# A change to a kernel

A Trainium2 kernel in raw Bass. Each change is traced through the code before it is run; then its result is given, and at the end why.

## The inputs

From the reference program:

~~~python
kernel_name = 'mk_gnn_resnorm_d1_gnn_r8_4e3f2a'
~~~

The reference program's inputs, by name, type and shape:

~~~text
x: float32 [1250, 768]
src: int32 [20000]
dst: int32 [20000]
L0_gnn_W1: float32 [768, 2048]
L0_gnn_att_src1: float32 [4, 512]
L0_gnn_att_dst1: float32 [4, 512]
L0_gnn_b1: float32 [2048]
L0_gnn_W2: float32 [2048, 768]
L0_gnn_att_src2: float32 [1, 768]
L0_gnn_att_dst2: float32 [1, 768]
L0_gnn_b2: float32 [768]
~~~

## The kernel

This version passes the check below. Parts that the changes do not touch are left out, as marked.

~~~python
from contextlib import ExitStack
import concourse.bass as bass
from concourse import mybir
F32 = mybir.dt.float32
F32R = mybir.dt.float32r
BF16 = mybir.dt.bfloat16
U16 = mybir.dt.uint16
I32 = mybir.dt.int32
ALU = mybir.AluOpType
ACT = mybir.ActivationFunctionType
AX = mybir.AxisListType
RMAX = bass.bass_isa.ReduceOp.max
N = 1250
E = 20000
B = 125
NB = N // B
PAIRS = E // (2 * B)
D = 768
H = 4
HC = 512
KD = D // 128
# ... lines 22 to 26 left out
DH = D // 2
SLOPE = 0.2
UP = 1 / SLOPE - 1
EPS = 1e-5
MASKED = -1.0e30
BANK = 512
BB = 4
CW = BB * B
TCH = [(0, BB), (BB, 2 * BB), (2 * BB, NB)]
SLOTS = E // B
# ... lines 37 to 43 stand in the diff
WD = (42, 42, 41)
WS = (0, 42, 84)
NW = 3 * NB
WM = 10 * 42
LG = 8
LV, LA = 16, 4
WQ = 4
TR = 3
# ... lines 52 to 58 stand in the diff
NG = 2 * H
CHUNKS = NG * NB
PR = 3
ER = 2
MR = 3
# ... lines 64 to 70 left out
RP = ((0, 112), (112, B))
RS = 16 * len(RP)
# ... lines 73 to 87 left out
def gat_kernel(nc, x, src, dst, W1, as1, ad1, b1, W2, as2, ad2, b2, out):
# ... lines 89 to 91 left out
    nb_d = nc.dram_tensor("mask_scratch", (NB, B, N), BF16, kind="Internal").ap()
    s2_d = nc.dram_tensor("score2_scratch", (NB, B), F32, kind="Internal").ap()
    hid_d = nc.dram_tensor("hidden_scratch", (N, HID), F32, kind="Internal").ap()
    with ExitStack() as ctx:
        def sem(name):
            return ctx.enter_context(nc.semaphore(name))
        cursor = [((nc.sbuf_base + 31) // 32) * 32]
        top = [cursor[0]]
        def sb(name, shape, dt):
            size = 1
            cursor[0] = (cursor[0] + 31) // 32 * 32
            for s in shape[1:]:
                size *= s
            size *= {F32: 4, F32R: 4, I32: 4, BF16: 2, U16: 2}[dt]
            t = nc.alloc_sbuf_tensor_at(name, shape, dt, offset=cursor[0])
            cursor[0] += ((size + 31) // 32) * 32
            top[0] = max(top[0], cursor[0])
            return t
        C = sb("counts", [B, NB, N], U16)
        ident = sb("ident", [128, 128], F32)
# ... lines 112 to 114 left out
        al = sb("al", [B, 2 * H, NB], F32)
        zero = sb("zero", [B, 1], F32)
        one = sb("one", [B, 1], F32)
        s_up = sb("s_up", [B, H, NB], F32)
        s_sl = sb("s_sl", [B, H, NB], F32)
# ... lines 120 to 137 left out
        w1raw = sb("w1raw", [128, KD, HC], F32)
        cursor[0] = base0
        xall = sb("xall", [B, NB, D], F32)
        cursor[0] = base0 + 3 * KD * HC * 4
        hx_at = cursor[0]
        hx = sb("hx", [B, NB, HC + ONES], F32R)
        hlo = sb("hlo", [B, NB, HC], F32R)
        base1 = cursor[0]
        cursor[0] = hx_at
# ... lines 147 to 177 stand in the diff
        xr_at = cursor[0]
        xr = sb("xr", [128, XR, 2, KD * B], F32R)
        b1row = sb("b1row", [B, HID], F32)
        vbuf_at = cursor[0]
        vbuf = sb("vbuf", [B, GT, HC], F32)
        ebuf = sb("ebuf", [B, ER, HC], F32)
        assert cursor[0] <= base_attr
        cursor[0] = base_attr + N * 4
        srow = sb("srow", [B, N], F32)
        junk = sb("junk", [B, N], BF16)
        nbm = sb("nbm", [B, MR, N], BF16)
        drow = sb("drow", [B, N], F32)
        grow = sb("grow", [B, N], F32)
        pbuf = sb("pbuf", [B, PR, GN], F32)
        cursor[0] = prologue_end
        ring = sb("ring", [B, 2, G, WM], BF16)
# ... lines 194 to 200 stand in the diff
        wtab = sb("wtab", [PAIRS, NW + 3], F32)
        slotid = sb("slotid", [PAIRS, 2, 2], F32)
        dmm = sb("dmm", [PAIRS, 2, 2], F32)
        hit = sb("hit", [PAIRS, 3, 2, NW], F32)
        key4 = sb("key4", [PAIRS, 2, 2, NW], F32)
        key = sb("key", [PAIRS, 2, NW], F32)
        kred = sb("kred", [2 * NW, 1], F32)
# ... lines 208 to 214 stand in the diff
        w2raw = sb("w2raw", [128, 6, D], F32)
        assert cursor[0] <= vbuf_at - HID * 4 + HC * 4
        w2late = sb("w2late", [128, 2, D], F32)
        cursor[0] = base0 + 2 * KC * D * 4
        h2f = sb("h2f", [B, NB, D], F32)
        arow2_at = cursor[0]
        tail_at = max(base_attr, arow2_at + 2 * 2 * GN * 4 + 64)
        cursor[0] = tail_at
# ... lines 223 to 227 left out
        cursor[0] = colid_at
        junk2 = sb("junk2", [B, N4], BF16)
        nbm2 = [sb("nbm2_0", [B, N4], BF16)]
        cursor[0] = base0 + 2 * KC * D * 4 + (NB - 1) * D * 4
        nbm2 += [sb(f"nbm2_{i}", [B, N4], BF16) for i in range(1, M2)]
        assert cursor[0] <= arow2_at
        cursor[0] = arow2_at + 4 * N + 24
        nbp = [sb("nbp0", [B, NB, QW], BF16)]
        assert cursor[0] <= tail_at
        cursor[0] = tail_at
        nbp.append(sb("nbp1", [B, NB, QW], BF16))
        cursor[0] = tail_at + HID * 4
        nbp.append(sb("nbp2", [B, NB, QW], BF16))
        cursor[0] = tail_at + 6 * N * 2
# ... lines 242 to 245 left out
        cursor[0] = tail_at
# ... lines 247 to 249 left out
        cursor[0] = arow2_at
        arow2 = sb("arow2", [B, N], F32)
        cursor[0] = tail_at + 6 * N * 2 + 4 * N + 4 * PR * GN + 4 * 3 * D + 192
        PT2 = [sb("PT2_2", [B, 2, GN], F32R)]
        cursor[0] = arow2_at
        PT2 += [sb(f"PT2_{i}", [B, 2, GN], F32R) for i in range(2)]
        assert cursor[0] <= tail_at
        cursor[0] = base0
        h2x = sb("h2x", [B, NB, D + ONES], F32R)
        h2lo = sb("h2lo", [B, NB, D], F32R)
        PT2 = [sb(f"PT2_{i}", [B, 2, GN], F32R) for i in range(3, PR2)] + PT2
        assert cursor[0] <= base0 + 2 * KC * D * 4
        y = h2f
        assert top[0] <= nc.sbuf_usable_end, (top[0], nc.sbuf_usable_end)
        PS = ctx.enter_context(nc.psum_tensor("ps", [128, 8, BANK], F32))
        ld_dst = sem("ld_dst")
# ... lines 266 to 279 stand in the diff
        ld_nbp = [sem(f"ld_nbp{i}") for i in range(QP)]
        ld_srow = sem("ld_srow")
        ld_drow = [sem(f"ld_drow{i}") for i in range(2)]
# ... lines 283 to 289 left out
        consts = sem("consts")
        consts_v = sem("consts_v")
        edges_f = sem("edges_f")
        ecol_ps = sem("ecol_ps")
# ... lines 294 to 297 left out
        keys_row = sem("keys_row")
        ekeys = sem("ekeys")
# ... lines 300 to 303 left out
        win_done = sem("win_done")
        strip_done = sem("strip_done")
        ct_ps = sem("ct_ps")
        ranges = sem("ranges")
        xt_ps = sem("xt_ps")
        xt_hi = sem("xt_hi")
        xt_lo = sem("xt_lo")
        w1_hi = sem("w1_hi")
        w1_lo = sem("w1_lo")
        h_hi = sem("h_hi")
        h_lo = sem("h_lo")
        mk_done = sem("mk_done")
# ... lines 316 to 322 stand in the diff
        tab_done = sem("tab_done")
        oh_free = sem("oh_free")
        rows_ps = sem("rows_ps")
# ... lines 326 to 333 stand in the diff
        m_neg = sem("m_neg")
        m_sb = sem("m_sb")
        g_done = sem("g_done")
        gbc_ps = sem("gbc_ps")
        gbc_sb = sem("gbc_sb")
# ... lines 339 to 346 left out
        up_sb = sem("up_sb")
# ... lines 348 to 381 left out
        def count_bank(s, c):
            return PS[0:B, 2 + 3 * s + c, 0:(TCH[c][1] - TCH[c][0]) * B]
# ... lines 384 to 452 left out
        def act_relu(act, c):
# ... lines 454 to 456 left out
            src, bias = (drow, s_up[:, h, b:b + 1]) if h < H else (drow2, s2_up[:, b:b + 1])
# ... lines 458 to 473 left out
        def act_exp(act, c):
            h, g, b = chunk_of(c)
            act.wait_ge(e_done, c + 1)
            bias = s_sl[:, h, b:b + 1] if h < H else s2_sl[:, b:b + 1]
            act.activation(pslot(c), pslot(c), ACT.Exp, scale=SLOPE, bias=bias).then_inc(p_done, 1)
        def dve_counts(dve, c):
            h, g, b = chunk_of(c)
            dve.wait_ge(p_done, c + 1)
            dve.scalar_tensor_tensor(pslot(c), pslot(c), 1.0, C[:, b, g * GN:(g + 1) * GN], ALU.min, ALU.mult).then_inc(pc_done, 1)
        def act_hi(act, c):
# ... lines 484 to 488 left out
            act.activation(hi_slot(c), pslot(c), ACT.Copy).then_inc(pt_hi, 1)
        def dve_lo(dve, c):
            dve.wait_ge(pt_hi, c + 1)
            dve.tensor_tensor(lo_slot(c), pslot(c), hi_slot(c).bitcast(F32), ALU.subtract).then_inc(pt_lo, 1)
        def dve_shift(dve, h, dcol):
            lo, hi = h * NB, (h + 1) * NB
            dve.wait_ge(mx_done if h < H else mx_all, hi if h < H else QP)
            dve.scalar_tensor_tensor(mneg[:, lo:hi], mx[:, lo:hi], -1.0, dcol, ALU.mult, ALU.subtract).then_inc(m_neg, 1)
            dve.wait_ge(m_neg, h + 1)
            dve.scalar_tensor_tensor(negm[:, lo:hi], mneg[:, lo:hi], SLOPE, mneg[:, lo:hi], ALU.mult, ALU.min).then_inc(m_sb, 1)
            dve.wait_ge(m_sb, h + 1)
            dve.scalar_tensor_tensor(gcol[:, lo:hi], negm[:, lo:hi], 1 / SLOPE, dcol, ALU.mult, ALU.add).then_inc(g_done, 1)
        @block.sync
# ... lines 502 to 507 stand in the diff
                                 .rearrange("(b p) d -> p b d", p=B)[lo:hi, :, :]).then_inc(ld_x[i], 16)
# ... lines 509 to 540 stand in the diff
                return row.rearrange("(o n) -> o n", o=1).broadcast_to([count, row.shape[0]])
            def load_drow(h, g):
                if h > 0:
                    sp.wait_ge(z_done, 2 * NB * (h - 1) + NB * (g + 1))
                for lo, hi in RP:
                    sp.dma_start(drow[lo:hi, g * GN:(g + 1) * GN], spread_row(rows_d[H + h, g * GN:(g + 1) * GN], hi - lo)
                                 ).then_inc(ld_drow[g], 16)
            def load_grow(h, g):
                sp.wait_ge(e_done, 2 * NB * (h - 1) + NB * (g + 1))
                for lo, hi in RP:
                    sp.dma_start(grow[lo:hi, g * GN:(g + 1) * GN],
                                 spread_row(g_d[h].rearrange("b p -> (b p)")[g * GN:(g + 1) * GN], hi - lo)).then_inc(ld_grow[g], 16)
            def store_shift(h):
                sp.wait_ge(g_done, h + 1)
                for lo, hi in RP:
                    sp.dma_start(g_d[h].rearrange("b p -> p b")[lo:hi, :], gcol[lo:hi, h * NB:(h + 1) * NB],
# ... lines 557 to 563 stand in the diff
                u = NB * (h - 1) + j
                if u >= XR:
                    sp.wait_ge(mk_done, NB + u - XR + 1)
                sp.dma_start(xr[:, u % XR, :, :].bitcast(F32), xT_d[j]).then_inc(ld_xr[u % XR], 16)
            def store_hid(n):
                h, j = n // NB, n % NB
                sp.wait_ge(hid_done, n + 1)
                for lo, hi in RP:
                    sp.dma_start(hid_d[j * B + lo:j * B + hi, h * HC:(h + 1) * HC], vbuf[lo:hi, n % GT, :]).then_inc(hid_stored[n % GT], 16)
# ... lines 573 to 576 left out
            def load_hb(b):
                all_stored(sp, b)
                if b >= 2:
# ... lines 580 to 597 stand in the diff
                load_srow(h + 1)
                for b in range(MR):
                    load_nb(h + 1, b)
# ... lines 601 to 606 left out
                if h + 2 < H:
                    sp.wait_ge(w1_lo, KD * (h + 2))
# ... lines 609 to 709 left out
            sp.wait_ge(out_stored, RS * (NB + 1))
        @block.gpsimd
        def _(pool):
            pool.memset(ident[:], 0.0).then_inc(consts, 1)
            pool.iota(colid[:], [[1, N]], base=0, channel_multiplier=0).then_inc(consts, 1)
            pool.memset(zero[:], 0.0)
            pool.memset(one[:], 1.0).then_inc(consts, 1)
            pool.iota(wtab[:], [[B, NB + 1], [WD[0], 3]], base=0, channel_multiplier=0,
                      allow_small_or_imprecise_dtypes=True).then_inc(consts, 1)
            pool.iota(slotid[:, 0, :], [[1, 2]], base=1, channel_multiplier=2,
                      allow_small_or_imprecise_dtypes=True).then_inc(consts, 1)
            pool.iota(slotid[:, 1, :], [[-1, 2]], base=SLOTS, channel_multiplier=-2,
                      allow_small_or_imprecise_dtypes=True).then_inc(consts, 1)
            pool.wait_ge(consts, 6)
# ... lines 724 to 729 stand in the diff
                                   W1hi[:, bass.ds(k, 1), :].bitcast(F32), ALU.subtract).then_inc(w1_lo, 1)
            def split_w2(c):
                pool.wait_ge(w2_hi, c + 1)
                pool.tensor_tensor(W2p[:, c, 1, :], w2_raw(c), W2p[:, c, 0, :].bitcast(F32), ALU.subtract
                                   ).then_inc(w2_lo_p, 1)
            for k in range(KD):
                split_w1(0, k)
# ... lines 737 to 752 left out
            def add_bias(n):
                pool.wait_ge(ld_xres[n % GT], RS * (n // GT + 1))
                pool.tensor_tensor(xres[n % GT][:], xres[n % GT][:], b2row[:], ALU.add).then_inc(xb_done, 1)
# ... lines 756 to 781 left out
        def _(act):
            def split_xT(j):
                act.wait_ge(xt_ps, j + 1)
# ... lines 785 to 787 left out
            def split_w1(k, h=0):
                act.activation(W1hi[:, k, :], w1raw[:, k, :], ACT.Copy).then_inc(w1_hi, 1)
            def split_h(u):
                act.wait_ge(mk_done, u + 1)
                act.activation(hx[:, u % NB, 0:HC], make_bank(u), ACT.Copy).then_inc(h_hi, 1)
            def slot_ones(g):
# ... lines 794 to 798 left out
                act.activation(oh_lo[:, lo:lo + LG, :], oh_lo[:, lo:lo + LG, :], ACT.Relu, scale=-1.0, bias=one[:]).then_inc(lo_made, 1)
            def shift_table(w):
                if w >= TR:
                    act.wait_ge(win_done, w - TR + 1)
                act.activation(table[:, w % TR, 0:win_cols(w)].rearrange("p (c n) -> p c n", c=NB), tab0[:, :, 0:WD[w % 3]], ACT.Copy,
                               bias=float(win_base(w))).then_inc(tab_done, 1)
            def strip_out(w):
                act.wait_ge(win_done, w + 1)
                act.activation(C[:, :, win_base(w):win_base(w) + WD[w % 3]], win_bank(w).rearrange("p (c n) -> p c n", c=NB), ACT.Copy
# ... lines 808 to 871 stand in the diff
                    act.wait_ge(hid_done, n - ER + 1)
                act.activation(ebuf[:, n % ER, :], vbuf[:, n % GT, :], ACT.Relu, scale=-1.0).then_inc(neg_done, 1)
                act.wait_ge(neg_done, n + 1)
                act.activation(ebuf[:, n % ER, :], ebuf[:, n % ER, :], ACT.Exp, scale=-1.0).then_inc(ex_done, 1)
# ... lines 876 to 882 left out
            def split_w2(c):
                act.wait_ge(ld_w2[c % W2F], 16 * (c // W2F + 1))
                act.activation(W2p[:, c, 0, :], w2_raw(c), ACT.Copy).then_inc(w2_hi, 1)
            for c in range(CHUNKS):
# ... lines 887 to 892 left out
                if g == 0 and 3 <= b < 3 + KD:
                    if h + 1 < H:
                        if b == 3:
                            act.wait_ge(ld_w1, 16 * (h + 2))
# ... lines 897 to 975 left out
        def _(dve):
# ... lines 977 to 996 left out
            dve.tensor_tensor(hit[:, 1, :, :], per_slot(wtab[:, 0:NW]), per_window(dmm[:, 1, :]), ALU.is_le).then_inc(plan, 1)
            dve.wait_ge(plan, 3)
            dve.tensor_tensor(hit[:, 2, :, :], hit[:, 0, :, :], hit[:, 1, :, :], ALU.mult).then_inc(plan, 1)
# ... lines 1000 to 1005 left out
            dve.wait_ge(ecol_ps, 1)
# ... lines 1007 to 1009 left out
            dve.tensor_scalar(hi_e, src_e, 1.0 / B, (1 - B) / (2 * B), ALU.mult, ALU.add).then_inc(ecol_sb, 1)
            dve.wait_ge(ecol_sb, 1)
            dve.tensor_scalar(hi_e, hi_e, 1.5 * 2.0 ** 23, None, ALU.add).then_inc(ecol_sb, 1)
            dve.wait_ge(ecol_sb, 2)
            dve.tensor_scalar(hi_e, hi_e, -1.5 * 2.0 ** 23, None, ALU.add).then_inc(ecol_sb, 1)
            dve.wait_ge(ecol_sb, 3)
            dve.scalar_tensor_tensor(elo[:, 0:SLOTS].rearrange("p (n u) -> p n u", u=2), hi_e, -float(B), src_e, ALU.mult, ALU.add
                                     ).then_inc(ekeys, 1)
            dve.scalar_tensor_tensor(ekey[:, 0:SLOTS].rearrange("p (n u) -> p n u", u=2), hi_e, float(N), dst_e, ALU.mult, ALU.add
                                     ).then_inc(ekeys, 1)
            dve.wait_ge(consts, 7)
            dve.tensor_copy(ident_b[:], ident[:]).then_inc(consts_v, 1)
            dve.wait_ge(keys_ps, 1)
            dve.tensor_reduce(kred[:], PS[0:2 * NW, 6, 0:PAIRS], AX.X, ALU.max).then_inc(keys_red, 1)
# ... lines 1024 to 1030 stand in the diff
                dve.tensor_scalar(rng_f[:, 0, 0:NW], row[:, 0, :], float(SLOTS - 1), None, ALU.min).then_inc(plan, 1)
                dve.wait_ge(plan, 8)
                dve.tensor_scalar(row[:, 1, :], row[:, 1, :], 1.0, 1.0 / G, ALU.max, ALU.mult).then_inc(plan, 1)
                dve.wait_ge(plan, 9)
                dve.tensor_scalar(row[:, 1, :], row[:, 1, :], (G - 1) / (2 * G), 1.5 * 2.0 ** 23, ALU.add, ALU.add).then_inc(plan, 1)
                dve.wait_ge(plan, 10)
                dve.tensor_scalar(rng_f[:, 1, 0:NW], row[:, 1, :], -1.5 * 2.0 ** 23, None, ALU.add).then_inc(plan, 1)
                dve.wait_ge(plan, 11)
                dve.tensor_tensor_scan(row[:, 2, :], ones1[:], rng_f[:, 1, 0:NW], 0.0, ALU.mult, ALU.add).then_inc(plan, 1)
                dve.wait_ge(plan, 12)
                dve.tensor_tensor(rng_f[:, 2, 0:NW], row[:, 2, :], rng_f[:, 1, 0:NW], ALU.subtract).then_inc(plan, 1)
# ... lines 1042 to 1044 left out
            dve.wait_ge(ekeys, 2)
# ... lines 1046 to 1051 left out
            def split_xT(j):
# ... lines 1053 to 1055 left out
                dve.tensor_tensor(xa[:, 1, 4:KD, j, :], PS[:, 7, 0:2 * B].rearrange("p (k n) -> p k n", k=2),
                                  xa[:, 0, 4:KD, j, :].bitcast(F32), ALU.subtract).then_inc(xt_lo, 1)
            def split_h(u):
                dve.wait_ge(h_hi, u + 1)
                dve.tensor_tensor(hlo[:, u % NB, :], make_bank(u), hx[:, u % NB, 0:HC].bitcast(F32), ALU.subtract).then_inc(h_lo, 1)
            def strip_of(b):
                dve.wait_ge(strip_done, 3 * b + 3)
# ... lines 1063 to 1080 stand in the diff
                    dve.wait_ge(win_done, w - 1)
                with dve.Fori(0, count) as i:
                    later = (i + 31) // 32
                    dve.wait_ge(oh_free, before * later + i + 1)
                    for v in range(G):
                        oh = dve.tensor_scalar(ring[:, w % 2, v, 0:win_cols(w)], table[:, w % TR, 0:win_cols(w)],
                                               ekey[:, bass.ds(at_slot(first, i, v), 1)], None, ALU.is_equal)
# ... lines 1088 to 1090 left out
            for w in range(NW):
                if w % WQ == 0:
                    plans = windows_plan(mybir.EngineType.DVE, w // WQ)
                one_hots(w, *plans[w % WQ])
                if XW <= w < XW + NB:
# ... lines 1096 to 1126 stand in the diff
                lo, hi = ((0, 2), (2, GT))[part]
                n = GT * q
                dve.wait_ge(ag, ag_block(q, hi - 1))
                first = lo * BANK + in_bank(lo) - 1
                step = BANK + in_bank(1) - in_bank(0)
                sums = PS[0:B, :, :].rearrange("p k n -> p (k n)")[:, first:first + (hi - lo - 1) * step + 1:step]
                dve.tensor_scalar(deps[:, n + lo:n + hi], sums, 1e-16, None, ALU.add).then_inc(d_eps, 1)
# ... lines 1134 to 1136 left out
            def evict(q, t):
                h, n = q // 2, GT * q + t
                if q > 0:
                    dve.wait_ge(hid_stored[t], RS * q)
                s = SPLIT[t]
                dve.scalar_tensor_tensor(vbuf[:, t, 0:s], acc_small(t), rden[:, n:n + 1], b1row[:, h * HC:h * HC + s], ALU.mult, ALU.add)
                dve.scalar_tensor_tensor(vbuf[:, t, s:HC], acc_big(t)[:, 0:HC - s], rden[:, n:n + 1], b1row[:, h * HC + s:(h + 1) * HC],
                                         ALU.mult, ALU.add).then_inc(v_done, 1)
# ... lines 1145 to 1160 left out
                    evict(q, t)
            for c in range(CHUNKS):
                h, g, b = chunk_of(c)
# ... lines 1164 to 1173 stand in the diff
                    if g == 1 and 3 <= b < 3 + GT:
                        maxima(h + 1, 2 * (b - 3))
                        maxima(h + 1, 2 * (b - 3) + 1)
                    if (g, b) == (1, 2 + GT):
                        dve_shift(dve, h + 1, al[:, H + h + 1, :])
                if g == 1 and h + 1 < H and b >= 3:
                    split_h(NB * (h + 1) + b - 3)
            def lo_w2(c):
                dve.wait_ge(w2_hi, c + 1)
                dve.tensor_tensor(W2p[:, c, 1, :], w2_raw(c), W2p[:, c, 0, :].bitcast(F32), ALU.subtract).then_inc(w2_lo, 1)
# ... lines 1184 to 1197 left out
            dve.wait_ge(ld_a2, 2 * RS)
            def scores2(b):
# ... lines 1200 to 1202 left out
                for v in range(2):
                    dve.scalar_tensor_tensor(a2junk[:, v, :], h2f[:, b, :], 1.0, a2row[:, v, :], ALU.mult, ALU.mult,
                                             accum_out=al2[:, v, b:b + 1]).then_inc(al2_done, 1)
# ... lines 1206 to 1263 left out
            def evict2(n):
# ... lines 1265 to 1267 left out
                last = parts[-1][0]
# ... lines 1269 to 1290 left out
            def norm(n):
                if n < NB - 1:
# ... lines 1293 to 1295 left out
                    for a in range(2):
                        last = dve.bn_stats(bnst[:, n, a, :], y[:, n, a * DH:(a + 1) * DH])
# ... lines 1298 to 1335 left out
        def _(pe):
            pe.wait_ge(consts, 7)
            pe.wait_ge(edges_f, 2)
# ... lines 1339 to 1350 stand in the diff
                if j >= 1:
                    pe.wait_ge(xt_lo, j)
                for k in range(KD):
                    t = pe.transpose(PS[:, 6 + k // 4, (k % 4) * B:(k % 4 + 1) * B],
                                     xall[:, j, k * 128:(k + 1) * 128],
                                     ident[0:B, 0:B])
                t.then_inc(xt_ps, 1)
            def products(dst, parts, start, stop, shared=False):
                (ahi, alo), (bhi, blo) = parts
                n = blo.shape[1]
                pe.matmul(dst, ahi, bhi, start=start, stop=False, skip_group_check=shared)
                pe.matmul(dst[:, 0:n], ahi, blo, start=False, stop=False, skip_group_check=shared)
                return pe.matmul(dst, alo, bhi, start=False, stop=stop, skip_group_check=shared)
            def h_block(j):
                if j == 0:
# ... lines 1366 to 1372 stand in the diff
                    t = products(make_bank(j), ((xa[:, 0, k, j, :], xa[:, 1, k, j, :]),
                                                (W1hi[:, k, :], W1lo[:, k, :])),
                                 k == 0, k == KD - 1)
                t.then_inc(mk_done, 1)
            def window(w, first, count, before):
                b, t0, n = w // 3, WS[w % 3], WD[w % 3]
                if w >= WRING:
                    pe.wait_ge(strip_done, w - WRING + 1)
# ... lines 1381 to 1391 left out
                pe.matmul(win_bank(w)[:, b * n:(b + 1) * n], ident_b[0:B, 0:B], ident_b[0:B, t0:t0 + n],
                          start=False, stop=True, skip_group_check=True).then_inc(win_done, 1)
            def transpose_counts(b):
                pe.wait_ge(strip16, b + 1)
                if b >= 1:
                    pe.wait_ge(nbs_done, b)
                for c in range(NB):
                    t = pe.matmul(PS[0:B, 3 + c // BB, (c % BB) * B:(c % BB + 1) * B], strip[:, c, :], ident_b[0:B, 0:B],
                                  start=True, stop=True)
# ... lines 1401 to 1408 stand in the diff
                t.then_inc(rows_ps, 1)
            def spread(col, place, lo=0, hi=NB):
                for b in range(lo, hi):
                    bank, at = place(b)
                    t = pe.matmul(PS[0:B, bank, at:at + B], col(b).broadcast_to([B, B]), ident[0:B, 0:B], start=True, stop=True)
                return t
            def four_from(bank):
                return lambda b: (bank + b // BB, b % BB * B)
# ... lines 1417 to 1419 left out
            pe.wait_ge(lo_pad, 2)
            pe.wait_ge(lo_made, LA)
            for w in range(NW):
# ... lines 1423 to 1453 stand in the diff
                b, half = n // 2, n % 2
                if half == 0:
                    pe.wait_ge(ld_hb[b % 2], RS * (b // 2 + 1))
# ... lines 1457 to 1462 left out
            def chunk(c):
# ... lines 1464 to 1474 left out
                for t in range(-1, GT):
# ... lines 1476 to 1479 left out
                    if t >= 0:
                        last = piece(t, False)
# ... lines 1482 to 1501 left out
            def mm_half(n):
                b, half = n // 2, n % 2
# ... lines 1504 to 1546 left out
            for c in range(NB):
                pe.wait_ge(pt_lo, CHUNKS + c + 1)
                pe.wait_ge(h2_lo, c + 1)
                for u, order in enumerate(ORDER2):
                    for t, i, first in order:
                        last = piece2(c, t, i, first)
                    if c == NB - 1 or u == GT - 1:
                        last.then_inc(ag2, 1)
            for t in range(GT):
                pe.wait_ge(y_b, (2, 3, GT, GT, GT + 1)[t])
                if t < GT - 1:
                    for b in range(NB):
                        if t == 0:
                            pe.wait_ge(pt_lo, CHUNKS + NB + b + 1)
                        for i in range(2):
                            last = piece2(NB + b, t, i, True)
                    last.then_inc(ag2, 1)
                else:
                    for i in (1, 0):
                        for b in range(NB):
                            last = piece2(NB + b, t, i, True)
# ... lines 1568 to 1585 left out
~~~

## The check

Each version is built for the chip and then run in the instruction-level simulator with its race detector on. The run must end, and the outputs must be finite and agree with the reference within bounds. A version can fail by a data race, a semaphore race, a deadlock, NaN or inf, wrong values, a read of memory that it has not written, or a refusal by the build. The simulator fills memory that was never written with NaN and refuses most reads of bytes that still belong to an earlier tile.

## Change 1, to the kernel above

~~~diff
--- before.py
+++ after.py
@@ -37,7 +37,6 @@
 G = 7
 GF = 3
 HB = 8
-FH = 2
 PADS = SLOTS + G - 1
 XA0 = 576
 STEPS = -(-SLOTS // G)
@@ -52,7 +51,10 @@
 WRING = 3
 XL = 2
 XP = 112
-XW = 2
+XW = 11
+FS = 10
+FU = 16
+WROW = 21
 XR = 3
 GT = NB // 2
 GN = GT * B
@@ -147,31 +149,30 @@
         oh_lo = sb("oh_lo", [B, PADS, B], BF16)
         assert cursor[0] <= base1 + XA0
         cursor[0] = base1
-        wa_f = sb("wa_f", [128, KD, 2 * H], F32)
+        cursor[0] += 192
         wahi = sb("wahi", [128, KD, 2 * H], F32R)
         walo = sb("walo", [128, KD, 2 * H], F32R)
         assert cursor[0] <= base1 + XA0
+        cursor[0] = base1 + XA0
+        w1f = sb("w1f", [128, H, KD, HC], F32)
         cursor[0] = base1 + XA0
         xa = sb("xa", [128, 2, KD, NB, B], F32R)
         base_attr = cursor[0]
         rows = sb("rows", [2 * H, N], F32)
         cursor[0] = base_attr
-        cursor[0] = base_attr + 2 * H * HC * 4 + 3 * 32 * KD * 2 + 2 * HC * 2
+        cursor[0] = base_attr + 2 * (N * 4 + 24) + 2528 + 2 * N * 2
+        nbs = [sb("nbs1", [B, N], BF16)]
+        table_at = cursor[0]
         table = sb("table", [B, TR, WM], U16)
         tab0 = sb("tab0", [B, NB, WD[0]], U16)
-        strip_at = cursor[0]
         strip = sb("strip", [B, NB, B], BF16)
-        nbs = sb("nbs", [B, N], BF16)
+        nbs.insert(0, sb("nbs0", [B, N], BF16))
         prologue_end = cursor[0]
         cursor[0] = base_attr
         dst_i = sb("dst_i", [PAIRS, 2, B], I32)
         src_i = sb("src_i", [PAIRS, 2, B], I32)
         dst_f = sb("dst_f", [PAIRS, 2, B], F32)
         src_f = sb("src_f", [PAIRS, 2, B], F32)
-        cursor[0] = base_attr
-        attr = sb("attr", [128, 2 * H, HC], F32)
-        junk_w = sb("junk_w", [128, 2, HC], BF16)
-        assert cursor[0] <= strip_at
         cursor[0] = base1
         PThi = sb("PThi", [B, PR, GN], F32R)
         PTlo = sb("PTlo", [B, PR, GN], F32R)
@@ -194,7 +195,6 @@
         zcols = sb("zcols", [B, WM], BF16)
         ekey = sb("ekey", [B, PADS], F32)
         elo = sb("elo", [B, PADS], F32)
-        ehi = sb("ehi", [B, SLOTS], F32)
         rng_i = sb("rng_i", [1, NW // WQ + 1, 4, WQ], U16)
         edge_end = cursor[0]
         cursor[0] = base_attr + 4 * 1024
@@ -208,7 +208,12 @@
         ones1 = sb("ones1", [1, NW], F32)
         row = sb("row", [1, 3, NW], F32)
         rng_f = sb("rng_f", [1, 4, (NW // WQ + 1) * WQ], F32)
-        assert cursor[0] <= prologue_end
+        an = sb("an", [2 * FU, 128], F32)
+        acz = sb("acz", [128, FU, 2 * H], F32)
+        wT = sb("wT", [128, 2, D], F32)
+        warow = sb("warow", [2 * H, D], F32)
+        ehi = sb("ehi", [B, SLOTS], F32)
+        assert cursor[0] <= table_at
         cursor[0] = base0
         W2p = sb("W2p", [128, KC, 2, D], F32R)
         cursor[0] = xr_at
@@ -266,14 +271,14 @@
         ld_src = sem("ld_src")
         ld_x = [sem(f"ld_x{i}") for i in range(NB // XL)]
         ld_w1 = sem("ld_w1")
-        ld_att = sem("ld_att")
-        ld_wk = [sem(f"ld_wk{i}") for i in range(3)]
+        ld_an = sem("ld_an")
+        ld_wf = [sem(f"ld_wf{i}") for i in range(2)]
         xT_stored = sem("xT_stored")
         ld_b1 = sem("ld_b1")
         ld_xr = [sem(f"ld_xr{i}") for i in range(XR)]
         hid_stored = [sem(f"hid_stored{i}") for i in range(GT)]
         rows_stored = sem("rows_stored")
-        nb_stored = sem("nb_stored")
+        nb_stored = [sem(f"nb_stored{i}") for i in range(2)]
         g_stored = sem("g_stored")
         ld_nb = [sem(f"ld_nb{i}") for i in range(MR)]
         ld_nb2 = [sem(f"ld_nb2{i}") for i in range(M2)]
@@ -316,7 +321,12 @@
         hx_one = sem("hx_one")
         strip16 = sem("strip16")
         nbs_done = sem("nbs_done")
-        wa_done = sem("wa_done")
+        acz_done = sem("acz_done")
+        wt_ps = sem("wt_ps")
+        wt_sb = sem("wt_sb")
+        wrow_ps = sem("wrow_ps")
+        wrow_sb = sem("wrow_sb")
+        wcol_ps = sem("wcol_ps")
         wa_hi = sem("wa_hi")
         wa_lo = sem("wa_lo")
         oh_done = sem("oh_done")
@@ -326,8 +336,6 @@
         rows_sb = sem("rows_sb")
         al_ps = sem("al_ps")
         al_sb = sem("al_sb")
-        bc_ps = sem("bc_ps")
-        bc_sb = sem("bc_sb")
         mx_done = sem("mx_done")
         mx_all = sem("mx_all")
         mx_last = sem("mx_last")
@@ -502,6 +510,12 @@
         def _(sp):
             sp.dma_start(dst_i[:], dst.rearrange("(p u e) -> p u e", u=2, e=B)).then_inc(ld_dst, 16)
             sp.dma_start(src_i[:], src.rearrange("(p u e) -> p u e", u=2, e=B)).then_inc(ld_src, 16)
+            sp.dma_start(an[0:FU, :], as1.rearrange("h (t p) -> (h t) p", p=128)).then_inc(ld_an, 16)
+            sp.dma_start(an[FU:2 * FU, :], ad1.rearrange("h (t p) -> (h t) p", p=128)).then_inc(ld_an, 16)
+            for i in range(2):
+                for k in range(KD):
+                    sp.dma_start(w1f[:, 2 * i:2 * i + 2, k, :], W1[k * 128:(k + 1) * 128, 2 * i * HC:(2 * i + 2) * HC]
+                                 .rearrange("p (h c) -> p h c", h=2)).then_inc(ld_wf[i], 16)
             for i in range(NB // XL):
                 for lo, hi in ((0, XP), (XP, B)):
                     sp.dma_start(xall[lo:hi, XL * i:XL * (i + 1), :], x[XL * i * B:XL * (i + 1) * B, :]
@@ -509,32 +523,19 @@
             def load_w1(h):
                 sp.dma_start(w1raw[:], W1[:, h * HC:(h + 1) * HC].rearrange("(k p) c -> p k c", p=128)
                              ).then_inc(ld_w1, 16)
-            sp.wait_ge(xt_ps, NB)
-            load_w1(0)
             for j in range(NB):
                 sp.wait_ge(xt_lo, j + 1)
                 for u in range(2):
                     sp.dma_start(xT_d[j, :, u, :].rearrange("p (k n) -> p k n", k=KD), xa[:, u, :, j, :].bitcast(F32)).then_inc(xT_stored, 16)
-            sp.wait_ge(ranges, 1)
-            sp.dma_start(attr[:, 0:H, :], as1.rearrange("(o h) c -> o h c", o=1).broadcast_to([128, H, HC])
-                         ).then_inc(ld_att, 16)
-            sp.dma_start(attr[:, H:2 * H, :], ad1.rearrange("(o h) c -> o h c", o=1).broadcast_to([128, H, HC])
-                         ).then_inc(ld_att, 16)
-            sp.wait_ge(xT_stored, 32 * NB)
-            sp.wait_ge(w1_hi, KD)
-            sp.wait_ge(w1_lo, KD)
-            for n in range(2 * KD):
-                if n >= 3:
-                    sp.wait_ge(wa_done, H * (n - 2))
-                sp.dma_start(w1raw[:, 2 * (n % 3):2 * (n % 3) + 2, :],
-                             W1[128 * (n // 2):128 * (n // 2) + 128, bass.ts(n % 2, 2 * HC)]
-                             .rearrange("p (a c) -> p a c", a=2)).then_inc(ld_wk[n % 3], 16)
-            sp.wait_ge(wa_done, 2 * H * KD)
-            load_w1(1)
+            load_w1(0)
             def load_nb(h, b):
                 i = NB * h + b
                 if i >= MR:
                     sp.wait_ge(mx_done, i - MR + 1)
+                if h == 0:
+                    sp.wait_ge(nb_stored[b % 2], RS * (b // 2 + 1) if b != 2 else RS * NB // 2)
+                if i == 2:
+                    sp.wait_ge(nb_stored[1], RS * NB // 2)
                 for lo, hi in RP:
                     sp.dma_start(nbm[lo:hi, i % MR, :], nb_d[b, lo:hi, :]).then_inc(ld_nb[i % MR], 16)
             def spread_row(row, count):
@@ -557,7 +558,8 @@
                                  allow_slow_non_contiguous=True).then_inc(g_stored, 16)
                 sp.wait_ge(g_stored, RS * h)
             def load_srow(h):
-                sp.wait_ge(mx_done, NB * h)
+                if h > 0:
+                    sp.wait_ge(mx_done, NB * h)
                 for lo, hi in RP:
                     sp.dma_start(srow[lo:hi, :], spread_row(rows_d[h], hi - lo)).then_inc(ld_srow, 16)
             def load_xr(h, j):
@@ -580,18 +582,22 @@
                     sp.wait_ge(ht_ps, 2 * b - 2)
                 for lo, hi in RP:
                     sp.dma_start(hblk[lo:hi, b % 2, :], hid_d[b * B + lo:b * B + hi, :]).then_inc(ld_hb[b % 2], 16)
-            sp.wait_ge(nb_stored, RS * NB)
-            for b in range(MR):
-                load_nb(0, b)
             sp.wait_ge(rows_sb, 3)
             sp.dma_start(rows_d[:, :], rows[:]).then_inc(rows_stored, 16)
             sp.wait_ge(rows_stored, 16)
+            load_srow(0)
+            for b in range(MR - 1):
+                load_nb(0, b)
+            sp.wait_ge(strip_done, NW)
             load_drow(0, 0)
+            load_drow(0, 1)
+            load_nb(0, MR - 1)
             for b in range(MR, NB):
                 load_nb(0, b)
-            sp.wait_ge(rows_ps, 3)
+            sp.wait_ge(w1_lo, KD)
+            sp.wait_ge(xT_stored, 32 * NB)
+            load_w1(1)
             sp.wait_ge(mk_done, NB)
-            load_drow(0, 1)
             for lo, hi in RP:
                 sp.dma_start(b1row[lo:hi, :], spread_row(b1, hi - lo)).then_inc(ld_b1, 16)
             for h in range(H - 1):
@@ -724,6 +730,7 @@
             pool.affine_select(out=ident[:], in_=ident[:], compare_op=ALU.not_equal, fill=1.0, base=0,
                                pattern=[[-1, 128]], channel_multiplier=1).then_inc(consts, 1)
             pool.iota(tab0[:], [[N, NB], [1, WD[0]]], base=0, channel_multiplier=0).then_inc(consts, 1)
+            pool.memset(acz[:], 0.0).then_inc(consts, 1)
             def split_w1(h, k):
                 pool.wait_ge(w1_hi, KD * h + k + 1)
                 pool.tensor_tensor(W1lo[:, bass.ds(k, 1), :], w1raw[:, bass.ds(k, 1), :],
@@ -808,64 +815,86 @@
                                ).then_inc(strip_done, 1)
             def mask_out(b):
                 act.wait_ge(ct_ps, b + 1)
-                if b >= 1:
-                    act.wait_ge(nb_stored, RS * b)
-                act.activation(nbs[:, 0:2 * CW].rearrange("p (a n) -> p a n", a=2), PS[0:B, 3:5, 0:CW], ACT.Copy,
+                if b >= 2:
+                    act.wait_ge(nb_stored[b % 2], RS * (b // 2))
+                act.activation(nbs[b % 2][:, 0:2 * CW].rearrange("p (a n) -> p a n", a=2), PS[0:B, 3:5, 0:CW], ACT.Copy,
                                scale=-MASKED, bias=MASKED)
-                act.activation(nbs[:, 2 * CW:N], PS[0:B, 5, 0:2 * B], ACT.Copy, scale=-MASKED, bias=MASKED).then_inc(nbs_done, 1)
+                act.activation(nbs[b % 2][:, 2 * CW:N], PS[0:B, 5, 0:2 * B], ACT.Copy, scale=-MASKED, bias=MASKED).then_inc(nbs_done, 1)
                 act.wait_ge(nbs_done, b + 1)
                 for lo, hi in RP:
-                    act.dma_start(nb_d[b, lo:hi, :], nbs[lo:hi, :]).then_inc(nb_stored, 16)
-            def row_out(to, set_):
-                p = 2 + 3 * set_
-                act.activation(to[:, 0:2 * CW].rearrange("p (a n) -> p a n", a=2), PS[0:B, p:p + 2, 0:CW], ACT.Copy)
-                return act.activation(to[:, 2 * CW:N], count_bank(set_, 2), ACT.Copy)
+                    act.dma_start(nb_d[b, lo:hi, :], nbs[b % 2][lo:hi, :]).then_inc(nb_stored[b % 2], 16)
+            def attention_columns():
+                act.wait_ge(ecol_ps, 1)
+                act.wait_ge(consts, 9)
+                for h in range(H):
+                    for v in range(2):
+                        lo = (v * H + h) * 4
+                        last = act.activation(acz[:, 4 * h:4 * h + 4, v * H + h], PS[:, 0, lo:lo + 4], ACT.Copy)
+                last.then_inc(acz_done, 1)
+            def weights_out(u):
+                act.wait_ge(wt_ps, u + 1)
+                act.activation(wT[:, u % 2, :].rearrange("p (a k) -> p a k", a=2), PS[:, 3:5, 0:DH], ACT.Copy).then_inc(wt_sb, 1)
+            def folded_rows_out():
+                act.wait_ge(wrow_ps, 1)
+                act.activation(warow[:, 0:DH], PS[0:2 * H, 5, 0:DH], ACT.Copy)
+                act.activation(warow[:, DH:D], PS[0:2 * H, 7, 0:DH], ACT.Copy).then_inc(wrow_sb, 1)
+            def score_rows_out(c):
+                act.wait_ge(rows_ps, c + 1)
+                act.activation(rows[:, TCH[c][0] * B:TCH[c][1] * B],
+                               PS[0:2 * H, 6 + c % 2, 0:(TCH[c][1] - TCH[c][0]) * B], ACT.Copy).then_inc(rows_sb, 1)
             act.wait_ge(consts, 8)
             for w in range(TR - 1):
                 shift_table(w)
+            attention_columns()
+            weights_out(0)
+            weights_out(1)
             act.wait_ge(ekeys, 2)
             for g in range(LA):
                 slot_ones(g)
+                weights_out(2 + 2 * g)
+                weights_out(3 + 2 * g)
             for w in range(NW):
                 if w + TR - 1 < NW:
                     shift_table(w + TR - 1)
                 if XW <= w < XW + NB:
                     split_xT(w - XW)
                 strip_out(w)
+                if FS + w < FU:
+                    weights_out(FS + w)
+                if w == FU - FS + 1:
+                    folded_rows_out()
+                if w == FU - FS + 2:
+                    act.wait_ge(wcol_ps, 1)
+                    act.activation(wahi[:], PS[:, 7, 0:2 * H * KD].rearrange("p (k v) -> p k v", k=KD), ACT.Copy).then_inc(wa_hi, 1)
                 if w % 3 == 1 and w >= 7:
                     mask_out((w - 7) // 3)
-                if w == XW + NB + 2:
-                    act.wait_ge(ld_w1, 16)
-                    for k in range(KD):
-                        split_w1(k)
+                if WROW < w <= WROW + 3:
+                    score_rows_out(w - WROW - 1)
+                    if w == WROW + 1:
+                        act.wait_ge(ld_w1, 16)
+                    split_w1(2 * (w - WROW) - 2)
+                    split_w1(2 * (w - WROW) - 1)
+                if w == WROW + 4:
+                    act.wait_ge(al_ps, 1)
+                    act.activation(al[:], PS[0:B, 7, 0:2 * H * NB].rearrange("p (b v) -> p v b", v=2 * H), ACT.Copy
+                                   ).then_inc(al_sb, 1)
+                    act.wait_ge(al_sb, 1)
+                    act.activation(s_up[:], al[:, 0:H, :], ACT.Copy, scale=UP)
+                    act.activation(s_sl[:], al[:, 0:H, :], ACT.Copy, scale=SLOPE).then_inc(up_sb, 1)
             act.activation(hx[:, :, HC:HC + ONES], ident[0:B, 0:ONES * NB].rearrange("p (b o) -> p b o", o=ONES), ACT.Copy, scale=0.0, bias=1.0
                            ).then_inc(hx_one, 1)
-            for j in range(HB):
+            for j in range(NB - 1):
                 if j in (1, 2):
                     mask_out(NB - 3 + j)
-                split_h(j)
-            act.wait_ge(wa_done, 2 * H * KD)
-            act.activation(wahi[:], wa_f[:], ACT.Copy).then_inc(wa_hi, 1)
-            for c in range(3):
-                act.wait_ge(rows_ps, c + 1)
-                act.activation(rows[:, TCH[c][0] * B:TCH[c][1] * B],
-                               PS[0:2 * H, 2 + c, 0:(TCH[c][1] - TCH[c][0]) * B], ACT.Copy).then_inc(rows_sb, 1)
-            act.wait_ge(al_ps, 1)
-            act.activation(al[:], PS[0:B, 5, 0:2 * H * NB].rearrange("p (b v) -> p v b", v=2 * H), ACT.Copy
-                           ).then_inc(al_sb, 1)
-            act.wait_ge(al_sb, 1)
-            act.activation(s_up[:], al[:, 0:H, :], ACT.Copy, scale=UP)
-            act.activation(s_sl[:], al[:, 0:H, :], ACT.Copy, scale=SLOPE).then_inc(up_sb, 1)
-            act.wait_ge(bc_ps, 1)
-            row_out(srow, 0).then_inc(bc_sb, 1)
-            for j in range(HB, NB):
                 split_h(j)
             act.wait_ge(up_sb, 1)
             act_relu(act, 0)
             act_relu(act, 1)
             act.wait_ge(gbc_ps, 1)
-            row_out(grow, 0).then_inc(gbc_sb, 1)
+            act.activation(grow[:, 0:2 * CW].rearrange("p (a n) -> p a n", a=2), PS[0:B, 2:4, 0:CW], ACT.Copy)
+            act.activation(grow[:, 2 * CW:N], PS[0:B, 4, 0:2 * B], ACT.Copy).then_inc(gbc_sb, 1)
             act_exp(act, 0)
+            split_h(NB - 1)
             def elu(n):
                 act.wait_ge(v_done, n + 1)
                 if n >= ER:
@@ -1024,7 +1053,7 @@
             def plan_row():
                 dve.wait_ge(keys_row, 1)
                 dve.wait_ge(consts_v, 5)
-                last, rv = PS[0:1, 5, 0:NW], PS[0:1, 5, NW:2 * NW]
+                last, rv = PS[0:1, 6, 2 * PAIRS:2 * PAIRS + NW], PS[0:1, 6, 2 * PAIRS + NW:2 * PAIRS + 2 * NW]
                 dve.tensor_scalar(row[:, 0, :], rv, -1.0, float(SLOTS), ALU.mult, ALU.add).then_inc(plan, 1)
                 dve.wait_ge(plan, 7)
                 dve.tensor_tensor(row[:, 1, :], last, row[:, 0, :], ALU.subtract)
@@ -1063,18 +1092,6 @@
                 if b >= 1:
                     dve.wait_ge(ct_ps, b)
                 dve.tensor_scalar(strip[:], C[:, :, b * B:(b + 1) * B], 1.0, None, ALU.min).then_inc(strip16, 1)
-            def fold(n):
-                k, half = n // 2, n % 2
-                if n == 0:
-                    dve.wait_ge(ld_att, 32)
-                    dve.wait_ge(win_done, NW)
-                dve.wait_ge(ld_wk[n % 3], 16 * (n // 3 + 1))
-                for i, v in enumerate((2 * half, H + 2 * half, 2 * half + 1, H + 2 * half + 1)):
-                    if 4 * n + i >= 2:
-                        dve.wait_ge(wa_done, 4 * n + i - 1)
-                    dve.tensor_tensor_reduce(out=junk_w[:, i % 2, :], in0=w1raw[:, 2 * (n % 3) + i // 2, :],
-                                             in1=attr[:, v, :], scale=1.0, scalar=0.0, op0=ALU.mult, op1=ALU.add,
-                                             accum_out=wa_f[:, k, v:v + 1]).then_inc(wa_done, 1)
             def one_hots(w, first, count, before):
                 dve.wait_ge(tab_done, w + 1)
                 if w >= 2:
@@ -1096,31 +1113,32 @@
                     split_xT(w - XW)
                 if w % 3 == 2 and w >= 5:
                     strip_of((w - 5) // 3)
-            for j in range(HB):
-                if j == 0:
-                    strip_of(NB - 1)
-                for n in range(FH * j, min(FH * j + FH, 2 * KD)):
-                    fold(n)
-                split_h(j)
-            dve.wait_ge(wa_hi, 1)
-            dve.tensor_tensor(walo[:], wa_f[:], wahi[:].bitcast(F32), ALU.subtract).then_inc(wa_lo, 1)
+                if w == FU - FS + 3:
+                    dve.wait_ge(wa_hi, 1)
+                    dve.tensor_tensor(walo[:], PS[:, 7, 0:2 * H * KD].rearrange("p (k v) -> p k v", k=KD), wahi[:].bitcast(F32), ALU.subtract
+                                      ).then_inc(wa_lo, 1)
             def maxima(h, b):
                 i = NB * h + b
                 dve.wait_ge(ld_nb[i % MR], RS * (i // MR + 1))
-                if b == 0 and h > 0:
-                    dve.wait_ge(ld_srow, RS * h)
+                if b == 0:
+                    dve.wait_ge(ld_srow, RS * (h + 1))
                 if i >= 1:
                     dve.wait_ge(mx_done, i)
                 dve.memset(gate[:], 0.0)
                 dve.tensor_tensor_reduce(out=junk[:], in0=nbm[:, i % MR, :], in1=srow[:], scale=1.0, scalar=-3.0e38,
                                          op0=ALU.add, op1=ALU.max, accum_out=mx[:, i:i + 1]).then_inc(mx_done, 1)
-            dve.wait_ge(al_sb, 1)
-            dve.wait_ge(bc_sb, 1)
-            for b in range(NB):
-                if b in (3, 5):
-                    split_h(HB + (b - 3) // 2)
-                maxima(0, b)
-            dve_shift(dve, 0, al[:, H, :])
+            strip_of(NB - 1)
+            for j in range(NB - 1):
+                split_h(j)
+                if j in (1, 2):
+                    maxima(0, j - 1)
+                if 3 <= j < 7:
+                    maxima(0, 2 * j - 4)
+                    maxima(0, 2 * j - 3)
+                if j == 7:
+                    dve.wait_ge(al_sb, 1)
+                    dve_shift(dve, 0, al[:, H, :])
+            split_h(NB - 1)
             dve_counts(dve, 0)
             dve.wait_ge(ld_b1, RS)
             def denominators(q, part):
@@ -1164,10 +1182,10 @@
                 dve_lo(dve, c)
                 if c + 1 < CHUNKS:
                     dve_counts(dve, c + 1)
+                if g == 0 and b < 3 and h > 0:
+                    split_h(NB * h + NB - 3 + b)
                 if b == 0 and c >= NB:
                     evict_group(c // NB - 1)
-                if g == 0 and b < 3 and h > 0:
-                    split_h(NB * h + NB - 3 + b)
                 if 3 <= b < 3 + GT and c >= NB:
                     elu(GT * (c // NB - 1) + b - 3)
                 if h + 1 < H:
@@ -1339,12 +1357,36 @@
             for n in range(4):
                 t = pe.transpose(PS[0:B, 7, n * PAIRS:(n + 1) * PAIRS], (dst_f, src_f)[n // 2][:, n % 2, :],
                                  ident[0:PAIRS, 0:PAIRS])
-            t.then_inc(ecol_ps, 1)
+            pe.wait_ge(ld_an, 32)
+            pe.transpose(PS[:, 0, 0:2 * FU], an[:], ident[0:2 * FU, 0:2 * FU]).then_inc(ecol_ps, 1)
+            def fold_step(i):
+                if i < FU:
+                    if i % (FU // 2) == 0:
+                        pe.wait_ge(ld_wf[i // (FU // 2)], 16 * KD)
+                    if i >= 1:
+                        pe.wait_ge(wt_sb, i)
+                    for k in range(KD):
+                        t = pe.transpose(PS[:, 3 + k // 3, k % 3 * 128:(k % 3 + 1) * 128],
+                                         w1f[:, i // 4, k, i % 4 * 128:(i % 4 + 1) * 128], ident[:, :])
+                    t.then_inc(wt_ps, 1)
+                if i >= 1:
+                    u = i - 1
+                    if u == 0:
+                        pe.wait_ge(acz_done, 1)
+                        pe.wait_ge(ekeys, 2)
+                    pe.wait_ge(wt_sb, u + 1)
+                    for a in range(2):
+                        t = pe.matmul(PS[0:2 * H, 5 + 2 * a, 0:DH], acz[:, u, :], wT[:, u % 2, a * DH:(a + 1) * DH],
+                                      start=u == 0, stop=u == FU - 1)
+                    if u == FU - 1:
+                        t.then_inc(wrow_ps, 1)
             pe.wait_ge(plan, 6)
             pe.transpose(PS[0:2 * NW, 6, 0:PAIRS], key[:].rearrange("p v w -> p (v w)"), ident[0:PAIRS, 0:PAIRS]
                          ).then_inc(keys_ps, 1)
             pe.wait_ge(keys_red, 1)
-            pe.transpose(PS[0:1, 5, 0:2 * NW], kred[:], ident[0:2 * NW, 0:2 * NW]).then_inc(keys_row, 1)
+            pe.transpose(PS[0:1, 6, 2 * PAIRS:2 * PAIRS + 2 * NW], kred[:], ident[0:2 * NW, 0:2 * NW]).then_inc(keys_row, 1)
+            for i in range(FS):
+                fold_step(i)
             def transpose_x(j):
                 if j % XL == 0:
                     pe.wait_ge(ld_x[j // XL], 32)
@@ -1366,7 +1408,7 @@
                     pe.wait_ge(xt_lo, NB)
                     pe.wait_ge(w1_hi, KD)
                     pe.wait_ge(w1_lo, KD)
-                    pe.wait_ge(strip_done, NW)
+                    pe.wait_ge(al_sb, 1)
                 if j >= 2:
                     pe.wait_ge(h_lo, j - 1)
                 for k in range(KD):
@@ -1401,8 +1443,12 @@
                 t.then_inc(ct_ps, 1)
             def score_rows(c):
                 lo, hi = TCH[c]
+                if c == 0:
+                    pe.wait_ge(xt_lo, NB)
+                if c == 2:
+                    pe.wait_ge(rows_sb, 1)
                 for k in range(KD):
-                    t = products(PS[0:2 * H, 2 + c, 0:(hi - lo) * B],
+                    t = products(PS[0:2 * H, 6 + c % 2, 0:(hi - lo) * B],
                                  ((wahi[:, k, :], walo[:, k, :]), (xa[:, 0, k, lo:hi, :].rearrange("p b n -> p (b n)"),
                                    xa[:, 1, k, lo:hi, :].rearrange("p b n -> p (b n)"))),
                                  k == 0, k == KD - 1)
@@ -1423,31 +1469,36 @@
                 if w % WQ == 0:
                     plans = windows_plan(mybir.EngineType.PE, w // WQ)
                 window(w, *plans[w % WQ])
+                if w == FU - FS + 1:
+                    pe.wait_ge(wrow_sb, 1)
+                    for k in range(KD):
+                        t = pe.transpose(PS[:, 7, 2 * H * k:2 * H * (k + 1)], warow[:, k * 128:(k + 1) * 128], ident[0:2 * H, 0:2 * H])
+                    t.then_inc(wcol_ps, 1)
                 if w % 3 == 1 and w >= 7:
                     transpose_counts((w - 7) // 3)
+                if FS + w <= FU:
+                    fold_step(FS + w)
                 if XW - 1 <= w < XW - 1 + NB:
+                    if w == XW - 1:
+                        pe.wait_ge(wa_lo, 1)
                     transpose_x(w - XW + 1)
-            for j in range(HB):
+                if WROW <= w < WROW + 3:
+                    score_rows(w - WROW)
+                if w == WROW + 3:
+                    pe.wait_ge(rows_sb, 3)
+                    for j in range(NB):
+                        t = pe.transpose(PS[0:B, 7, 2 * H * j:2 * H * (j + 1)], rows[:, j * B:(j + 1) * B],
+                                         ident[0:2 * H, 0:2 * H])
+                    t.then_inc(al_ps, 1)
+            for j in range(NB - 1):
                 h_block(j)
                 if j < 2:
                     transpose_counts(NB - 2 + j)
-            pe.wait_ge(wa_hi, 1)
-            pe.wait_ge(wa_lo, 1)
             pe.wait_ge(nbs_done, NB)
-            for c in range(3):
-                score_rows(c)
-            pe.wait_ge(rows_sb, 3)
-            for j in range(NB):
-                t = pe.transpose(PS[0:B, 5, 2 * H * j:2 * H * (j + 1)], rows[:, j * B:(j + 1) * B],
-                                 ident[0:2 * H, 0:2 * H])
-            t.then_inc(al_ps, 1)
-            pe.wait_ge(al_sb, 1)
-            spread(lambda b: al[:, 0, b:b + 1], four_from(2)).then_inc(bc_ps, 1)
-            for j in range(HB, NB):
-                h_block(j)
-            pe.wait_ge(bc_sb, 1)
+            pe.wait_ge(strip_done, NW)
             pe.wait_ge(g_done, 1)
             spread(lambda b: gcol[:, b:b + 1], four_from(2)).then_inc(gbc_ps, 1)
+            h_block(NB - 1)
             pe.wait_ge(hx_one, 1)
             pe.wait_ge(gbc_sb, 1)
             def transpose_h(n):
~~~

### Trace

**Step 1. Hunks in order.**
- Constants: `FH` goes; `XW` becomes 11; `FS=10`, `FU=16`, `WROW=21` arrive.
- SBUF: `wa_f`, `attr`, `junk_w` go. `w1f` is laid over `xa`. `nbs` becomes two tiles. `table`, `tab0`, `strip` move. `an`, `acz`, `wT`, `warow`, `ehi` join the plan area, under `assert cursor[0] <= table_at`.
- Semaphores: `ld_an`, `ld_wf[2]`, `nb_stored[2]`, `acz_done`, `wt_*`, `wrow_*`, `wcol_ps` arrive; `bc_*`, `wa_done`, `ld_att`, `ld_wk` go.
- SP: new loads of `an` and `w1f` and a new `load_srow(0)`; `load_nb` for h = 0, `load_drow(0,0)` and `load_drow(0,1)` are released earlier.
- Pool: a memset of `acz`, with an increment of `consts`.
- ACT: the copies of the weight folding stand before and inside the window loop; `mask_out` alternates two buffers; score rows leave banks 6 and 7.
- DVE: `fold` goes; `walo` is taken from PSUM; the order of `maxima` and `split_h` changes; the key row moves to bank 6.
- PE: `fold_step` before and inside the window loop, the transposes of `warow` and score rows inside it.

**Step 2. Offsets from `base_attr`, in bytes.** `sb` aligns to 32 and rounds sizes up.
- `srow`: 5000 aligns to 5024, and the cursor ends at 10048.
- `junk`: 10048, ends 12576.
- `nbm`: 3 x 2500 = 7500 bytes from 12576, cursor 20096. Slots start at 12576, 15076, 17576.
- `drow`: 20096 to 25096. Half g=0 is 20096 to 22596; half g=1 is 22596 to 25096.
- `nbs1`: the cursor is 2*5024 + 2528 + 5000 = 17576, aligned to 17600; bytes 17600 to 20100.
- `table_at` = 20128; `table` 2520 bytes; `tab0` 22656 to 23496; `strip` 23520 to 26020; `nbs0` 26048 to 28548.

**Step 3. Does the plan area fit?** From 4096: wtab 160, slotid 32, dmm 32, hit 736, key4 480, key 256, kred 32, ones1 128, row 384, rng_f 512 reach 6848. Then `an` 7360, `acz` 7872, `wT` 14016, `warow` 17088, `ehi` 17728. The limit is 20128, so the assertion holds. `ehi` overlaps the first 128 bytes of `nbs1`, but its DVE use ends before `ekeys` reaches 2, and ACT waits `ekeys` before any `mask_out`.

**Step 4. Are the new operands written first?** `acz` is zeroed with the ninth `consts` increment, and `act.wait_ge(consts, 9)` precedes the copies. `an` is awaited at 32 by PE, and each half of `w1f` at 16*KD = 96, which is all six of its DMAs. Only full totals are awaited, so shared DMA semaphores are harmless here.

**Step 5. Do the folding steps keep their PSUM banks?** Step 0 writes banks 3 and 4; step 1 waits `wt_sb` 1; step 16 falls at w = 6 and only accumulates. Banks 5 and 7 each hold one accumulation group with `start` at u = 0. At w = 7 PE window 7 is followed by `pe.wait_ge(wrow_sb, 1)`, so bank 5 is evacuated before `transpose_counts(0)` uses banks 3 to 5. `pe.wait_ge(wa_lo, 1)` at w = 10 guards bank 7 before `transpose_x(0)`. These orders hold.

**Step 6. `w1f` against `xa`.** The first `split_xT` follows `xt_ps` 1, which PE raises after its last `w1f` transpose; the Trainium skill states that matmuls start and complete in program order. `wahi` lies at base1 + 192, where the tail of `oh_lo` may lie depending on `ONES`, which is left out. The bytes in question are padding slots; that is not pursued further.

**Step 7. The two mask buffers.** `mask_out(2)` waits `nb_stored[0] >= 32` before rewriting `nbs[0]`, and `mask_out(9)` waits `nb_stored[1] >= 128`. `load_nb(0,0)` and `load_nb(0,1)` wait 32 each, which cannot be filled by later stores because those are issued only after 32. `nbm` slots 0 and 1 end at 17576, below `nbs1`. Slot 2 overlaps `nbs1`, and `load_nb(0,2)` waits both semaphores at RS*NB//2 = 160. That overlap is guarded.

**Step 8. Is `drow` guarded in the same manner?** SP runs:
`sp.wait_ge(strip_done, NW)`, `load_drow(0, 0)`, `load_drow(0, 1)`, and only then `load_nb(0, MR - 1)`.
For h = 0 `load_drow` adds no wait of its own. So both halves are issued once `strip_done` is 30. The earlier SP waits are `rows_sb` 3, `rows_stored` and the first store of each mask buffer (32); none concerns the last blocks.
The removed order had `load_drow(0,1)` behind `sp.wait_ge(mk_done, NB)` and `load_drow(0,0)` behind `nb_stored >= RS * NB`. Both guards are gone from these loads.

**Step 9. Who still uses those bytes after `strip_done` = 30?** `strip` occupies 23520 to 26020, so 23520 to 25096 lies inside the g=1 half of `drow`, on the same 125 partitions.
On DVE, `strip_of(8)` comes at w = 29, and after the loop `strip_of(NB - 1)` runs: `dve.wait_ge(strip_done, 3 * b + 3)` is 30 for b = 9, and it also waits `ct_ps` 9. It then writes all of `strip`. So this write begins only after the same value that releases the SP load.
On PE, `transpose_counts(8)` and `transpose_counts(9)` sit after `h_block(0)` and `h_block(1)`, and read `strip`. In the loop, w = 28 is the last one, giving b = 7.
Hence blocks 8 and 9 are both transposed after the window loop.

**Step 10. Does some other wait order the pair?** The DMA would have to wait `ct_ps` 10, `nbs_done` 10 or a matching `nb_stored`; the wait for 160 stands one line after the two `load_drow` calls. In the opposite direction, DVE or PE would have to wait `ld_drow[1]` before `strip_of(9)`; the printed lines there wait only `strip_done`, `ct_ps`, `strip16` and `nbs_done`. The DMA write therefore races the DVE writes and the PE reads of blocks 8 and 9.

**Step 11. The other half.** `drow` starts at 20096 and `nbs1` ends at 20100, so the first score column shares four bytes with the last two mask columns. `mask_out(9)` writes `nbs[1]` after the strip loop, and its store reads it; `load_drow(0,0)` is ordered with neither. This is a second, smaller conflict of the same kind.

**Step 12. Do the later waits close?** `load_nb(0,2)` needs `mask_out(9)`, which needs `transpose_counts(9)`, after `h_block(1)`. DVE reaches `maxima(0,2)` only at j = 3, after `split_h(0..3)`. No cycle appears in the printed lines.

**Step 13. Weighing.** No build refusal was found, and the early folding looks ordered. The unordered SP write over `strip` exists on every schedule, since no semaphore joins the two sides. Spoiled masks or scores could follow, but the detector should meet the overlap first. The forecast is a data race between `load_drow(0, 1)` and the last uses of `strip`.

Verdict before the run: it fails with a data race (chance of passing: 5 in 100).

### Result

The version failed with a data race.

~~~text
RaceCondition: Single-core race (core 0)
WRITE(drow_103) without proper synchronization with prior op READ(nbs1_85) that updates nb_stored1 to 112, but this WRITE only waited on nb_stored1 >= 96. Both are SDMA packets (numbered per (queue, engine) ring, over the whole run, in the order their producers registered them): prior is packets on HWDGE queue of Activation (qActDynamicHW) engines 0,1,2,3,4,5,6,7,8,9,10,11,12,13,14,15 (#14 on engine 0); current is packets on HWDGE queue of SP (qSPDynamicHW) engines 0,1,2,3,4,5,6,7,8,9,10,11,12,13,14,15 (#54 on engine 0): different DMA queues, and nothing but a waited semaphore orders packets a [cut]
Prior Instruction I-1512 : ACT DMACopy wait:S[nbs_done]>=8 out=[dt.bfloat16@mask_scratch_set+1093750:[[1250, 112], [1, 1250]]] in=[dt.bfloat16@nbs1_85_set:[[1250, 112], [1, 1250]]] queue=qActDynamicHW mode=Copy oob_is_err=True cce_op=AluOpType.bypass single_packet=False ant_dge_precooked=True  update:S[nb_stored1]+=16
Current Instruction I-238 :  SP DMACopy wait:S[strip_done]>=30 out=[dt.float32@drow_103_set:[[1250, 112], [1, 625]]] in=[dt.float32@rows_scratch_set+5000:[[0, 112], [1, 625]]] queue=qSPDynamicHW mode=Copy oob_is_err=True cce_op=AluOpType.bypass single_packet=False ant_dge_precooked=True  update:S[ld_drow0]+=16
~~~

## Trying a fix

Step 11 names this overlap: `load_drow(0, 0)` over the four-byte tail of `nbs1`. The reported read is block 7's store (1093750 = 7 x 156250), not block 9's; the message is cut. Moving both loads behind `load_nb(0, MR - 1)`, which waits 160 twice, mends step 9's `strip` conflict too.

~~~diff
--- before.py
+++ after.py
@@ -590,7 +590,7 @@
                 load_nb(0, b)
             sp.wait_ge(strip_done, NW)
+            load_nb(0, MR - 1)
             load_drow(0, 0)
             load_drow(0, 1)
-            load_nb(0, MR - 1)
             for b in range(MR, NB):
                 load_nb(0, b)
~~~

Both totals of 160 mean that all twenty stores have read `nbs`, hence `nbs_done` is 10 and the last `strip` reads are over; `strip_done` 30 still covers `table` and `tab0`. No count or offset changes. `mask_out(9)` depends on no `drow` load in the printed lines, so a deadlock is unlikely. The risk left is a second fault later in the run, among the moved `maxima`, the projection or left-out lines. Chance of passing: 77 in 100.

The patched version passed the check.

The pass confirms that the reported race is gone; the patched version was not run on a chip. The patch cures the fault. It also mends the `strip` conflict, which no run tested alone. It orders slightly more than needed: neither half of `drow` touches `nbs0`, yet both loads now wait for its stores too. Given up is the overlap of these two loads with the last mask stores.

## Why change 1 failed

Only a waited completion semaphore orders DMAs on different HWDGE queues; the message and the Trainium skill's page "DMA: Bandwidth & Descriptors" both say so. Before change 1, `load_drow(0, 0)` stood behind `sp.wait_ge(nb_stored, RS * NB)`, the completion of every mask store. The data can be spoiled on a chip too: `mask_out(9)` can overwrite the first score, or a store can carry score bytes.

The trace in hindsight. Steps 8 and 11 hold the cause: the lost wait and the four-byte overlap. Step 11 named `mask_out(9)`, whereas the message names the store of `mask_out(7)`. Step 13 is false in its forecast, "a data race between `load_drow(0, 1)` and the last uses of `strip`": the pair ranked smaller came first. Step 8 is false in "The earlier SP waits are `rows_sb` 3, `rows_stored` and the first store of each mask buffer": SP also waits `xt_lo` up to 10; the conclusion stands. The strip race of steps 9 and 10 follows from the code, is not reported by the message, and is absent in the patched version. Step 6 rested on `ONES`, which is left out, and closed without proof; the patched version leaves `wahi` and `walo` where they were and passes.

To carry over. When a load moves ahead of a wait or a buffer is re-laid by hand, compute both byte ranges after rounding. Then see that waits or explicit drains, direct or through other engines, put every write of the old buffer's shared bytes, even four, every engine's read of them and every read by a store on another queue, or on other DMA engines of the same queue, before the load; for such a store on an HWDGE queue that means a waited completion semaphore.
